# A change to a kernel

A Trainium2 kernel in raw Bass. Each change is traced through the code before it is run; then its result is given, and at the end why.

## The inputs

The reference program's inputs, by name, type and shape:

~~~text
L0_attn_a_hidden_states: float32 [2, 1024, 128]
L0_attn_a_Wq: float32 [128, 256]
L0_attn_a_Wk: float32 [128, 256]
L0_attn_a_Wv: float32 [128, 1024]
L0_attn_a_Wo: float32 [1024, 128]
L0_attn_b_rkv_w: float32 [768, 128]
L0_attn_b_out_w: float32 [128, 256]
L0_attn_b_time_decay: float32 [128]
L0_attn_b_time_first: float32 [128]
L0_attn_b_time_decay_rev: float32 [128]
L0_attn_b_time_first_rev: float32 [128]
L0_ffn_wqkv: float32 [2, 128, 1536]
L0_ffn_q_scale: float32 [2, 64]
L0_ffn_k_scale: float32 [2, 64]
L0_ffn_wo: float32 [2, 512, 128]
L0_ffn_ln_g: float32 [2, 128]
L0_ffn_ln_b: float32 [2, 128]
L0_ffn_w1: float32 [2, 128, 682]
L0_ffn_b1: float32 [2, 682]
L0_ffn_w2: float32 [2, 341, 128]
L0_ffn_b2: float32 [2, 128]
~~~

## The kernel

This version passes the check below. Parts that the changes do not touch are left out, as marked.

~~~python
import math
from contextlib import ExitStack
import numpy as np
import concourse.bass as bass
from concourse import mybir
B, N, D = 2, 1024, 128
P = 128
NT = N // P
TOK = B * N
CH = 512
NCH = TOK // CH
LN_EPS = 1e-5
AH, AF, AV = 16, 16, 64
HG = 4
# ... lines 15 to 17 left out
DEPTH, HEADS, DH, WIN = 2, 8, 64, 64
INNER = HEADS * DH
HID = int(D * 4 * 2 / 3)
HC = [(c * P, min(P, HID - c * P)) for c in range(-(-HID // P))]
NG = DEPTH * NT
# ... lines 23 to 25 left out
F32 = mybir.dt.float32
# ... lines 27 to 30 left out
COL_LN_G, COL_LN_B, COL_B2, COL_B1 = 0, DEPTH, 2 * DEPTH, 3 * DEPTH
COL_R = COL_B1 + DEPTH * 2 * len(HC)
COLS = COL_R + 4
GELU_SET = "gelu_and_others"
EXP_SET = "natural_log_exp_and_others"
def shape_constants():
    ident = np.eye(P, dtype=np.float32)
    mean = np.full((P, P), 1.0 / D, np.float32)
    m, n = np.arange(P)[:, None], np.arange(P)[None, :]
    causal = (m <= n).astype(np.float32)
    weight = np.full((P, P), 2.0, np.float32)
    weight[9::9, 0] = 1.0
    for h in range(HG):
        weight[32 * h:32 * h + 27:9, 1] = 1.0
    square = np.stack([ident, ident - mean, mean, weight, causal], axis=1)
    q, k = np.arange(WIN)[:, None], np.arange(WIN)[None, :]
# ... lines 47 to 56 stand in the diff
    freqs = (t[:, None] * inv_freq[None, :]).astype(np.float32)
    freqs = np.concatenate([freqs, freqs], axis=-1).astype(np.float64)
    base = ((half + 0.4 * DH) / (1.4 * DH)).astype(np.float32)
    power = ((t - N // 2) / float(WIN // 2)).astype(np.float32)
    scale = base[None, :].astype(np.float64) ** power[:, None].astype(np.float64)
    scale = np.concatenate([scale, scale], axis=-1)
    sign = np.where(np.arange(DH) < DH // 2, -1.0, 1.0)
    cos, sin = np.cos(freqs), np.sin(freqs) * sign
    rot = np.stack([cos * scale * QK_SCALE, cos / scale, sin * scale * QK_SCALE, sin / scale])
    rot = rot.reshape(4, NT, P, DH).transpose(2, 0, 1, 3).astype(np.float32)
    return (np.ascontiguousarray(square), np.ascontiguousarray(mask.astype(mybir.dt.np(BF16))),
            ident.astype(mybir.dt.np(BF16)), np.ascontiguousarray(rot))
def build(nc, t_in, out):
    nc.disable_value_cache = True
    ctx = ExitStack()
    with ctx:
# ... lines 73 to 75 left out
            if isinstance(value, int) and value <= 0:
                return
            eng.wait_ge(s, value)
        bank = ctx.enter_context(nc.psum_tensor("bank", [P, 8, CH], F32))
        ps = [bank[:, i, :] for i in range(8)]
        def sb(name, shape, dt=F32, stack=None):
            return (stack or ctx).enter_context(nc.sbuf_tensor(name, shape, dt))
        xT = sb("xT", [P, B, N])
        y0 = sb("y0", [P, B, 1 + N])
        square = sb("square", [P, 5, P])
        identB = sb("identB", [P, P], BF16)
        ident, centre, mean, weight, causal = (square[:, k, :] for k in range(5))
        cols = sb("cols", [P, COLS])
        eps_col = sb("eps_col", [P, 3])
# ... lines 90 to 96 stand in the diff
        ld_x, ld_const = sem("ld_x"), sem("ld_const")
        ld_tab, ld_qkv, tab_done = sem("ld_tab"), sem("ld_qkv"), sem("tab_done")
        set_up, x_turned, x_in = sem("set_up"), sem("x_turned"), sem("x_in")
        ln_added, ln_centred, ln_squared = sem("ln_added"), sem("ln_centred"), sem("ln_squared")
        ln_var, ln_logged, ln_scaled, ln_done = (sem("ln_var"), sem("ln_logged"), sem("ln_scaled"),
                                                 sem("ln_done"))
        st = sem("stored")
        def y0_chunk(c):
            b, h = divmod(c * CH, N)
            return y0[:, b, 1 + h:1 + h + CH]
        def x_chunk(c):
            b, h = divmod(c * CH, N)
            return xT[:, b, h:h + CH]
        def ln_tensor(pe, n):
# ... lines 111 to 156 left out
        x_ready = [lambda e, c: e.wait_ge(x_in, c + 1),
                   lambda e, c: e.wait_ge(a_x, 2 * B * NHG),
                   lambda e, c: e.wait_ge(ln_added, c + 1),
                   lambda e, c: e.wait_ge(r_x, c + 1)]
        def load_first(sp):
            for c in range(NCH):
                sp.dma_start(x_tok[:, 4 * c:4 * c + 4, :],
                             t_in["x"].rearrange("b (t p) d -> p (b t) d", p=P)[:, 4 * c:4 * c + 4, :])\
                    .then_inc(ld_x, 16)
                if c == 0:
                    sp.dma_start(square[:, :, :], t_in["square"]).then_inc(ld_const, 16)
                    sp.dma_start(identB[:, :], t_in["identB"]).then_inc(ld_const, 16)
                    sp.dma_start(cols[:, :], t_in["cols"]).then_inc(ld_const, 16)
# ... lines 170 to 176 stand in the diff
                        .then_inc(ld_tab, 16)
            sp.dma_start(wqkv[:, :, :], t_in["wqkv"].rearrange("l p n -> p l n")).then_inc(ld_qkv, 16)
        def set_constants(pool):
            pool.memset(eps_col[:, 0:1], LN_EPS).then_inc(set_up, 1)
            pool.memset(eps_col[:, 1:2], 0.5 * math.log(SS_SHIFT)).then_inc(set_up, 1)
            pool.memset(eps_col[:, 2:3], 1.0).then_inc(set_up, 1)
            pool.memset(y0[:, :, 0:1], 0.0).then_inc(set_up, 1)
        def scale_tables(pool):
            pool.wait_ge(ld_tab, 16 * (3 + 2 * DEPTH))
            HF = DH // 2
            for l in range(DEPTH):
                for k in range(2):
                    for i, lo, hi, g0 in ((k, 0, DH, 0), (2 + k, 0, HF, HF), (2 + k, HF, DH, 0)):
                        t_ = rot[:, l, i, :, lo:hi]
                        pool.tensor_tensor(t_, t_, gains[:, k, l, g0:g0 + hi - lo].unsqueeze(1)
                                           .to_broadcast([P, NT, hi - lo]), ALU.mult).then_inc(tab_done, 1)
# ... lines 193 to 199 left out
        def copy_input(act):
            act.wait_ge(set_up, 4)
# ... lines 202 to 204 left out
        with ExitStack() as s0:
            x_tok = sb("x_tok", [P, TOK // P, D], stack=s0)
        start = dict(load_first=load_first, load_tables=load_tables, set_constants=set_constants,
                     scale_tables=scale_tables, turn_input=turn_input, copy_input=copy_input)
        linear_attention(nc, t_in, sb, sem, bank, ps, dram, xT, y0, ident, causal, weight, eps_col,
                         a_x, at_least, y0_chunk, ln_done, lambda eng: normalise(0, eng), start)
        F = ffn_sems(sem)
        def run_ffn(call, n):
            ffn(nc, t_in, sb, ps, F, call, y0, y_done, ident, centre, mean, identB, eps_col, cols, at_least,
                wqkv, mask, rot, ld_tab, ld_qkv, tab_done,
                lambda eng: normalise(n, eng))
        run_ffn(0, 1)
        rwkv(nc, t_in, sb, sem, bank, ps, xT, y0, cols, r_x,
             lambda eng: normalise(2, eng), lambda eng, c: eng.wait_ge(ln_done, 2 * NCH + c + 1))
        run_ffn(1, 3)
        store_out(nc, sb, sem, ps, out, xT, ident, st, add_stream,
                  lambda e, c: e.wait_ge(ln_added, NCH + c + 1))
def store_out(nc, sb, sem, ps, out, xT, ident, st, add_stream, x_ready):
    turned, copied = sem("out_turned"), sem("out_copied")
    with ExitStack() as stack:
        o_tok = sb("o_tok", [P, TOK // P, D], stack=stack)
# ... lines 226 to 253 left out
def linear_attention(nc, t_in, sb, sem, bank, ps, parts, xT, y0, ident, causal, weight, eps_col,
                     a_x, at_least, y0_chunk, ln_done, normalise, start):
    NV = AV + 1
    XF, XE, REACH = 1 + AF, 1 + AF + (1 + AF) // 2, 1 + (1 + AF) // 2
    XM, REST = P // REACH, 32
    PARTS_OF = ((0, XM), (XM, XF))
    PAIR, HALF = 2, P // 2
    NIT = B * NHG
    ALL = NIT * NT
    ld_w, ld_wo = sem("a_ld_w"), sem("a_ld_wo")
# ... lines 264 to 286 left out
    with ExitStack() as stack:
        def s(name, shape, dt=F32):
            return sb(name, shape, dt, stack)
# ... lines 290 to 329 left out
        def features(eng, main, rest_, x, done):
            lead = [list(d) for d in x.ap][:-1]
            for out, (lo, hi) in zip((main, rest_), PARTS_OF):
                own = x[:, :, lo:hi].unsqueeze(3).to_broadcast([P, HG, hi - lo, REACH])
                reach = bass.AP(tensor=x.tensor, offset=x.offset + lo, ap=[*lead, [1, hi - lo], [1, REACH]])
                out = out[:, :, 0:(hi - lo) * REACH].rearrange("p h (i d) -> p h i d", d=REACH)
                last = eng.tensor_tensor(out, own, reach, ALU.mult)
            last.then_inc(done, 1)
        with ExitStack() as early:
            part = sb("part", [P, 4, 3, 2, CH], BF16, early)
            rest = sb("rest", [P, 2, CH], F32, early)
            NQK = 4 * NCH
            with nc.Block() as block:
                @block.sync
                def _(sp):
# ... lines 345 to 351 left out
                    sp.dma_start(wqk[:, 0, :], t_in["a_wq"]).then_inc(ld_w, 16)
                    sp.dma_start(wqk[:, 1, :], t_in["a_wk"]).then_inc(ld_w, 16)
                    sp.dma_start(wv[:, :], t_in["a_wv"]).then_inc(ld_w, 16)
# ... lines 355 to 447 left out
        with nc.Block() as block:
            @block.sync
            def _(sp):
                sp.dma_start(wo[:, :, :], t_in["a_wo"].rearrange("(c p) n -> p c n", p=P)).then_inc(ld_wo, 16)
# ... lines 452 to 479 left out
            def _(pe):
                def scores(n):
# ... lines 482 to 485 left out
                    for h in range(HG):
                        last = pe.matmul(score_bank[n % 2][:, h * P:(h + 1) * P],
                                         k_stack[0:KROWS, s_ % 2, h, j * P:(j + 1) * P],
                                         q_stack[0:KROWS, s_ % 2, h, j * P:(j + 1) * P],
                                         start=True, stop=True, skip_group_check=True)
                    last.then_inc(scored, 1)
                def own_tile(n):
# ... lines 493 to 495 left out
                    for h in range(HG):
                        for r in range(0, P, HALF):
                            last = pe.matmul(y_of(h)[r:r + HALF], sq_diag[:, n % 2, h, r:r + HALF],
                                             values[:, j, hg * HG + h, :],
                                             start=(h % PAIR == 0), stop=(j == 0), skip_group_check=True)
                    if j == 0:
                        last.then_inc(y_summed, 1)
                def earlier_tiles(n):
# ... lines 504 to 509 left out
                    side = i % 2
                    st = state[:, (keys_with(n - 1) - 1) % 2]
                    for h in range(HG):
                        for r in range(0, P, HALF):
                            pe.matmul(y_of(h)[r:r + HALF], f_main[:, side, h, r:r + HALF], st[:, h, :],
                                      start=False, stop=False, skip_group_check=True)
                    pe.wait_ge(f_rest_out, i)
                    for r in range(0, P, HALF):
                        for p in range(PAIR):
                            rows = slice(p * HALF, (p + 1) * HALF)
                            last = pe.matmul(bank[r:r + HALF, 2 + p, 0:PAIR * NV], f_rest[rows, side, r:r + HALF],
                                             st[rows, HG:HG + PAIR, :].rearrange("p h e -> p (h e)"),
                                             start=False, stop=True, skip_group_check=True)
                    last.then_inc(y_summed, 1)
                def update(n):
# ... lines 525 to 530 left out
                    for h in range(HG):
                        for r in range(0, P, HALF):
                            pe.matmul(state_bank[r:r + HALF, h * NV:(h + 1) * NV],
                                      feat_k[:, made % 2, h, r:r + HALF], values[:, j, hg * HG + h, :],
                                      start=(j == 0 and h == 0), stop=(j == NT - 2), skip_group_check=True)
                    for h in range(HG):
                        at = (HG + h % PAIR) * NV
                        last = pe.matmul(state_bank[REST * h:REST * (h + 1), at:at + NV],
                                         rest_k[:, made % 2, h, :], values[:, j, hg * HG + h, :],
                                         start=False, stop=(j == NT - 2), skip_group_check=True)
# ... lines 541 to 561 left out
                def output(g, c):
                    if g < 0:
                        return
                    s_, half = divmod(g, 2)
                    if c == 0:
                        pe.wait_ge(ld_wo, 16)
                        pe.wait_ge(y_copied, s_ * NT + (half + 1) * (NT // 2))
                        at_least(pe, a_x, g)
                    last = pe.matmul(out_bank, wo[:, 2 * (s_ % NHG) + c, :],
                                     y_feat[:, c, half * CH:(half + 1) * CH], start=(c == 0), stop=(c == 1))
# ... lines 572 to 655 left out
            def _(dve):
                def mask_own(n):
# ... lines 658 to 661 left out
                    dve.scalar_tensor_tensor(sq_diag[:, n % 2], sq[:, n % 2], 1.0,
                                             causal.unsqueeze(1).to_broadcast([P, HG, P]),
# ... lines 664 to 673 left out
                def normalise_tile(n):
# ... lines 675 to 682 left out
                    dve.tensor_tensor(y_tok[:, n % 2].rearrange("p (a h e) -> p a h e", a=2, h=PAIR),
                                      yb[:, :, :, 0:AV], zr.unsqueeze(3).to_broadcast([P, 2, PAIR, AV]), ALU.mult)\
                        .then_inc(y_out, 1)
                def add_heads(g):
                    s_, half = divmod(g, 2)
                    dve.wait_ge(heads_out, g + 1)
                    dst = xT[:, s_ // NHG, half * CH:(half + 1) * CH]
# ... lines 690 to 693 left out
                for n in range(ALL):
                    s_, j, hg = place(n)
                    mask_own(n + 1)
                    last = n == ALL // B - 1
                    if not last:
                        query_features(n + 2)
                    if j == 7:
                        add_heads(2 * s_)
                    if j == 3 and s_:
                        add_heads(2 * s_ - 1)
                    normalise_tile(n)
                    if last:
                        for v in range(1, UNITS_B, 2):
                            take_tokens(dve, 1, v, token_bank[v % 4])
# ... lines 708 to 714 stand in the diff
    return {n: sem("f_" + n) for n in names}
def ffn(nc, t_in, sb, ps, S, call, y0, y_done, ident, centre, mean, identB, eps_col, cols, at_least,
        wqkv, mask, rot, ld_tab, ld_qkv, tab_done, normalise):
    G0 = call * NG
    with ExitStack() as stack:
# ... lines 720 to 725 stand in the diff
        h = s("h", [P, 2, B, P])
        qk_sq = s("qk_sq", [P, 2 * INNER])
        ss = s("ss", [P, B, 3, 2 * HEADS])
        qk_scale = s("qk_scale", [P, B, 2 * HEADS])
        rot_a = s("rot_a", [P, B, 2 * INNER])
        rot_b = s("rot_b", [P, B, 2 * INNER])
        v_nat = s("v_nat", [P, 2, B, INNER])
        v_mix = s("v_mix", [P, 2, B, INNER])
        qT = s("qT", [P, 2, B, HEADS // 2, P])
        kT = s("kT", [P, 2, B, HEADS // 2, P])
        neg_max = s("neg_max", [P, B, 2, HEADS // 2])
        prob = s("prob", [P, B, HEADS, P])
        p_sum = s("p_sum", [P, B, HEADS])
# ... lines 739 to 754 left out
        sim_bank = ps[3:5]
# ... lines 756 to 758 left out
        HORDER = (1, 2, 0)
# ... lines 760 to 764 left out
            with eng.Fori(2, NG // 2) as pair:
                stage(eng.snap(pair * 2), 0, True, True, True, True)
                stage(eng.snap(pair * 2 + 1), 1, True, True, True, True)
            stage(NG, 0, False, True, True, True)
            stage(NG + 1, 1, False, False, True, True)
            stage(NG + 2, 0, False, False, False, True)
        def run(on, *calls):
            if on:
                for f, *args in calls:
                    f(*args)
        def known(eng, value):
            return value if isinstance(value, int) else eng.snap(value)
        def cap(value, most):
            return min(value, most) if isinstance(value, int) else value
# ... lines 779 to 785 stand in the diff
                   var_log=1, var_inv=1, normed=1, affine=1, hid_mm=3, gelu_done=3, hid_done=3, w2_done=1)
        def mixed(eng, g, par):
            if isinstance(g, int) and g < 0:
                return
            w(eng, f"v_mixed_{par}", g * 16 + (32 if par == 0 else 16))
        with nc.Block() as block:
            @block.sync
            def _(sp):
                def load_wo(l):
                    sp.dma_start(wo[:, :, :], t_in["wo"][l].rearrange("(c p) n -> p c n", p=P))\
                        .then_inc(S["ld_wo"], 16)
                def load_w1(l):
                    sp.dma_start(w1[:, :], t_in["w1"][l]).then_inc(S["ld_w1"], 16)
                def load_w2(l):
                    full = HID // P
                    sp.dma_start(w2[:, 0:full, :], t_in["w2"][l, 0:full * P, :]
                                 .rearrange("(c p) n -> p c n", p=P)).then_inc(S["ld_w2"], 16)
                    sp.dma_start(w2[0:HC[-1][1], full, :], t_in["w2"][l, full * P:HID, :]).then_inc(S["ld_w2"], 16)
# ... lines 804 to 806 left out
                def stage(g, par):
                    w(sp, "v_out", 2 * g + 2)
                    w(sp, "pv_done", 2 * g - 2)
                    for rows, src in ((slice(0, WIN), par), (slice(WIN, P), 1 - par)):
                        sp.dma_start(v_mix[rows, par], v_nat[rows, src]).then_inc(S[f"v_mixed_{par}"], 16)
# ... lines 812 to 818 left out
                sp.wait_ge(S["ld_wo"], 16 * (2 * call + 1))
                load_wo(1)
                w(sp, "hid_mm", 3 * NT)
                sp.wait_ge(S["ld_w1"], 16 * (2 * call + 1))
                load_w1(1)
                w(sp, "w2_done", NT)
                sp.wait_ge(S["ld_w2"], 32 * (2 * call + 1))
# ... lines 826 to 830 left out
            def _(pe):
                def stage(g, par, on1, on2, on3, on4):
                    if on2:
                        g2, par2 = g - 1, 1 - par
                    if on3:
                        g3, par3 = g - 2, par
                    if on4:
                        g4 = g - 3
                    if on1:
                        layer1 = known(pe, g // NT * (3 * INNER))
                    def project(b, parts=(0, 1, 2)):
                        if b == 0:
                            w(pe, "h_in", 2 * g + 2)
                        if 0 in parts:
                            w(pe, "qk_rotated", 2 * g + b)
                        for k in parts:
                            bank = (*qk_bank, v_bank)[k]
                            if k == 2:
                                w(pe, "v_out", 2 * g + b)
                                if b == 0:
                                    w(pe, "normed", g - 2)
                                else:
                                    w(pe, "hid_done", 3 * g - 6)
                            last = pe.matmul(bank[:, :], h[:, par, b, :],
                                             wqkv_flat[:, bass.ds(layer1 + k * INNER, INNER)],
# ... lines 856 to 871 stand in the diff
                            for half in range(2):
                                rows, bank = slice(half * DH, half * DH + DH), sim_bank[half]
                                pe.matmul(bank[0:WIN, o:o + WIN], q[rows, 0:WIN], k_[rows, 0:WIN],
                                          start=False, stop=False, skip_group_check=True)
                                pe.matmul(bank[WIN:P, o:o + P], q[rows, WIN:P], k_[rows, 0:P],
                                          start=False, stop=True, skip_group_check=True)
                                last = pe.matmul(bank[0:WIN, o + WIN:o + P], q[rows, 0:WIN], kp[rows, WIN:P],
                                                 start=False, stop=True, skip_group_check=True)
                                if hh == 3:
                                    last.then_inc(S["sim_done"], 1)
                    def turn_qk(b, m):
                        w(pe, "qk_normed", 2 * m + b + 1)
                        for k in range(2):
                            w(pe, ("p_out_lo", "p_out_hi")[k], 2 * m - 1 + b)
                            w(pe, ("q_out", "k_out")[k], 2 * m + b)
                            for c in range(INNER // P):
                                last = pe.transpose(turn_bank[k][:, c * P:(c + 1) * P],
                                                    rot_a[:, b, k * INNER + c * P:k * INNER + (c + 1) * P], ident)
                            last.then_inc(S["qk_turned"], 1)
                    def turn_p(b, m):
                        w(pe, "p_normed", 2 * m + b + 1)
                        for hd in range(HEADS):
                            if hd % 4 == 0:
                                if b == 1 and on4:
# ... lines 896 to 902 left out
                    def attend(b, m, slot):
# ... lines 904 to 907 left out
                        else:
                            w(pe, "o_out_0", m + 1)
                            if on4:
                                at_least(pe, y_done, G0 + g4 + 1)
                        for pr in range(HEADS // 2):
                            if pr == HEADS // 4:
                                w(pe, "p_out_hi", 2 * m + b + 1)
                            for half, vals in enumerate((v_mix, v_nat)):
                                for sub in range(2):
                                    hd = 2 * pr + sub
                                    last = pe.matmul(
                                        m_bank[sub * DH:(sub + 1) * DH, pr * P + half * WIN:pr * P + (half + 1) * WIN],
                                        vals[:, slot, b, hd * DH:(hd + 1) * DH],
                                        probT[:, b, hd, half * WIN:(half + 1) * WIN],
                                        start=True, stop=True, skip_group_check=True)
                        last.then_inc(S["pv_done"], 1)
                    def out_proj():
                        pe.wait_ge(S["ld_wo"], (g3 // NT + (2 * call + 1)) * 16)
                        w(pe, "o_out_0", g3 + 1)
                        w(pe, "o_out_1", g3 + 1)
                        for c in range(INNER // P):
                            last = pe.matmul(m_bank[:, 0:BP], wo[:, c, :], oT[:, par3, c].rearrange("p b n -> p (b n)"),
                                             start=(c == 0), stop=(c == INNER // P - 1), skip_group_check=True)
                        last.then_inc(S["wo_done"], 1)
                    def take_mean_off():
                        w(pe, "h2_in", 2 * g3 + 2)
                        if on1:
                            w(pe, "v_out", 2 * g + 2)
                        elif on4:
                            w(pe, "hid_done", 3 * g4 + 3)
                        pe.matmul(v_bank[:, BP:2 * BP], centre, h2[:, :, :].rearrange("p b n -> p (b n)"),
                                  start=True, stop=True, skip_group_check=True).then_inc(S["centred"], 1)
                    def variance():
                        w(pe, "squared", g3 + 1)
                        pe.matmul(v_bank[:, 0:BP], mean, c_sq[:, :], start=True, stop=True, skip_group_check=True)\
                            .then_inc(S["var_done"], 1)
                    def hidden(c):
                        w(pe, "affine", g4 + 1)
                        if c == HORDER[0]:
                            pe.wait_ge(S["ld_w1"], (g4 // NT + (2 * call + 1)) * 16)
                        if hid_bank[c] is v_bank:
                            w(pe, "v_out", cap(2 * g4 + 7, 2 * NG))
                        else:
                            k = turn_bank.index(hid_bank[c])
                            w(pe, ("q_out", "k_out")[k], cap(2 * g4 + 5, 2 * NG))
                            w(pe, ("p_out_lo", "p_out_hi")[k], cap(2 * g4 + 3, 2 * NG))
                        c0, m = HC[c]
                        for k in range(2):
                            last = pe.matmul(hid_bank[c][0:m, k * BP:(k + 1) * BP],
                                             w1[:, k * HID + c0:k * HID + c0 + m], hn[:, :],
                                             start=True, stop=True, skip_group_check=True)
                        last.then_inc(S["hid_mm"], 1)
                    def down():
                        w(pe, "hid_done", 3 * g4 + 3)
                        pe.wait_ge(S["ld_w2"], (g4 // NT + (2 * call + 1)) * 32)
                        w(pe, "mid_done", g4 + 1)
                        w(pe, "o_out_0", cap(g4 + 2, NG))
                        for c, (c0, m) in enumerate(HC):
                            last = pe.matmul(m_bank[:, 0:BP], w2[0:m, c, :], hid[0:m, c, :],
                                             start=(c == 0), stop=(c == len(HC) - 1), skip_group_check=True)
                        last.then_inc(S["w2_done"], 1)
                    run(on1, (project, 0))
                    run(on4, *((hidden, c) for c in HORDER))
                    run(on2, (similar, 0))
                    run(on3, (turn_p, 1, g - 2))
                    run(on4, (down,))
                    run(on1, (project, 1))
                    run(on3, (attend, 1, g - 2, par))
                    run(on2, (turn_qk, 1, g - 1))
                    run(on3, (out_proj,))
                    run(on2, (similar, 1))
                    run(on3, (take_mean_off,))
                    run(on2, (turn_p, 0, g - 1))
                    run(on3, (variance,))
                    run(on1, (turn_qk, 0, g))
                    run(on2, (attend, 0, g - 1, 1 - par))
# ... lines 984 to 990 stand in the diff
                def stage(g, par, on1, on2, on3, on4):
                    if on2:
                        g2, par2 = g - 1, 1 - par
                    if on3:
                        g3, par3 = g - 2, par
                    if on4:
                        g4 = g - 3
                        cols_b1 = [known(act, g4 // NT * (2 * len(HC)) + (COL_B1 + len(HC) + c)) for c in HORDER]
                    def square_qk(b):
                        w(act, "ss_in", 2 * g + b)
                        for k in range(2):
                            w(act, "qk_done", 4 * g + 2 * b + k + 1)
                            act.activation(qk_sq[:, k * INNER:(k + 1) * INNER], qk_bank[k][:, :], ACT.Square)\
                                .then_inc(S["qk_squared"], 1)
                    def norms(b, g):
                        w(act, "ss_clipped", 2 * g + b + 1)
                        act.activation(ss[:, b, 2, :], ss[:, b, 1, :], ACT.Ln, scale=SS_SHIFT).then_inc(S["ss_log"], 1)
                        w(act, "ss_log", 2 * g + b + 1)
# ... lines 1009 to 1011 left out
                    def softmax(b, halves):
                        w(act, "p_turned", 4 * g2 + 2 * b - 2)
                        w(act, "sum_inv", 2 * g2 + b - 1)
                        for half in halves:
                            w(act, "max_done", 4 * g2 + 2 * b + half + 1)
                            for hh in range(4):
                                hd = 2 * hh + half
                                last = act.activation(prob[:, b, hd, :], sim_bank[half][:, hh * P:(hh + 1) * P],
                                                      ACT.Exp, bias=neg_max[:, b, half, hh:hh + 1],
# ... lines 1021 to 1033 left out
                    def copy_qk(b, m, slot):
                        w(act, "qk_turned", 4 * m + 2 * b + 1)
                        w(act, "sim_done", 4 * m - 6 + 2 * b)
# ... lines 1037 to 1039 left out
                        w(act, "sim_done", 4 * m - 2 + 2 * b)
# ... lines 1041 to 1047 left out
                    def gelu(i):
                        c = HORDER[i]
# ... lines 1050 to 1052 left out
                        act.activation(gel[0:m, i, :], hid_bank[c][0:m, BP:2 * BP], ACT.Gelu,
                                       bias=cols[0:m, bass.ds(cols_b1[i], 1)]).then_inc(S["gelu_done"], 1)
# ... lines 1055 to 1060 left out
                    run(on4, (act.preload_act_table_set, GELU_SET), (gelu, 0), (gelu, 1), (gelu, 2))
                    run(on3, (copy_o,))
                    run(on4, (act.preload_act_table_set, EXP_SET))
                    run(on2, (norms, 1, g - 1))
                    run(on3, (copy_p, 1, g - 2))
                    run(on2, (softmax, 0, (0, 1)))
                    run(on1, (square_qk, 1))
                    run(on2, (copy_qk, 1, g - 1, 1 - par))
                    run(on1, (norms, 0, g))
                    run(on3, (square_centred,))
                    run(on2, (copy_p, 0, g - 1))
                    run(on3, (inverse_std,))
                    run(on2, (softmax, 1, (0, 1)))
                    run(on1, (copy_qk, 0, g, par))
# ... lines 1075 to 1077 left out
            def _(dve):
                def shifted(eng, out, buf, at, s_):
                    eng.tensor_copy(out[0:D // 2], buf[0:D // 2, :, bass.ds(at + 1, P)]).then_inc(s_, 1)
                    eng.tensor_copy(out[D // 2:D], buf[D // 2:D, :, bass.ds(at, P)]).then_inc(s_, 1)
                def stage(g, par, on1, on2, on3, on4):
                    if on2:
                        g2, par2 = g - 1, 1 - par
                    if on1:
                        at1 = known(dve, g % NT * P)
                        tab1 = known(dve, g // NT * (4 * NT * DH) + g % NT * DH)
                    if on4:
                        g4 = g - 3
                        at4 = known(dve, g4 % NT * P + 1)
                        col_g, col_b, col_b2 = (known(dve, g4 // NT + c) for c in (COL_LN_G, COL_LN_B, COL_B2))
                        cols_b1 = [known(dve, g4 // NT * (2 * len(HC)) + (COL_B1 + c)) for c in HORDER]
                    if on3:
                        g3, par3 = g - 2, par
                        at3 = known(dve, g3 % NT * P)
                        at3_1 = known(dve, at3 + 1)
                    def take_in():
                        at_least(dve, y_done, G0 + g - 3)
                        w(dve, "qkv_done", 2 * g - 2)
                        shifted(dve, h[:, par], y0, at1, S["h_in"])
                    def copy_values(b):
                        w(dve, "qkv_done", 2 * g + b + 1)
                        w(dve, "pv_done", 2 * g - 3 + b)
                        if b == 0:
                            mixed(dve, g - 1, 1 - par)
                        dve.tensor_copy(v_nat[:, par, b, :], v_bank[:, :]).then_inc(S["v_out"], 1)
                    def rotate(b, k):
                        if k == 0:
                            w(dve, "qk_turned", 4 * g + 2 * b - 2)
                        w(dve, "qk_squared", 4 * g + 2 * b + k + 1)
                        x = qk_bank[k][:, :].rearrange("p (h d) -> p h d", d=DH)
                        ra = rot_a[:, b, k * INNER:(k + 1) * INNER].rearrange("p (h d) -> p h d", d=DH)
                        rb = rot_b[:, b, k * INNER:(k + 1) * INNER].rearrange("p (h d) -> p h d", d=DH)
                        HF = DH // 2
                        def tab(i, lo, hi):
                            return rot_flat[:, bass.ds(tab1 + (i * NT * DH + lo), hi - lo)]\
                                .unsqueeze(1).to_broadcast([P, HEADS, hi - lo])
# ... lines 1118 to 1122 left out
                    def norms(b, g):
                        w(dve, "qk_squared", 4 * g + 2 * b + 2)
                        w(dve, "ss_log", 2 * g + b - 1)
                        dve.tensor_reduce(ss[:, b, 0, :], qk_sq[:, :].rearrange("p (h d) -> p h d", d=DH),
                                          AX.X, ALU.add).then_inc(S["ss_in"], 1)
                        w(dve, "ss_in", 2 * g + b + 1)
                        dve.tensor_scalar(ss[:, b, 1, :], ss[:, b, 0, :], 1e-24, None, ALU.max)\
                            .then_inc(S["ss_clipped"], 1)
                    def maxima(b):
                        for half in range(2):
                            w(dve, "sim_done", 4 * g2 + 2 * b + half + 1)
                            dve.tensor_reduce(neg_max[:, b, half, :],
                                              sim_bank[half][:, :].rearrange("p (h n) -> p h n", n=P),
# ... lines 1136 to 1147 left out
                    def add_attention():
                        w(dve, "wo_done", g3 + 1)
                        at = bass.ds(at3_1, P)
# ... lines 1151 to 1156 left out
                    def normalise_mid():
# ... lines 1158 to 1162 left out
                        dve.tensor_scalar(hn[:, :], normed[:, :], cols[:, bass.ds(col_g, 1)],
                                          cols[:, bass.ds(col_b, 1)], ALU.mult, ALU.add).then_inc(S["affine"], 1)
                    def gate(i):
                        c = HORDER[i]
# ... lines 1167 to 1170 left out
                        dve.scalar_tensor_tensor(hid[0:m, c, :], hid_bank[c][0:m, 0:BP],
                                                 cols[0:m, bass.ds(cols_b1[i], 1)],
                                                 gel[0:m, i, :], ALU.add, ALU.mult).then_inc(S["hid_done"], 1)
                    def give_out():
                        w(dve, "h_in", cap(2 * g4 + 4, 2 * NG))
                        w(dve, "w2_done", g4 + 1)
                        at = bass.ds(at4, P)
                        dve.scalar_tensor_tensor(y0[:, :, at], m_bank[:, 0:BP].rearrange("p (b n) -> p b n", b=B),
                                                 cols[:, bass.ds(col_b2, 1)], y1[:, :, at], ALU.add, ALU.add)\
                            .then_inc(y_done, 1)
                    run(on1, (take_in,))
                    run(on4, (normalise_mid,))
                    run(on2, (norms, 1, g - 1))
                    run(on3, (invert_sums, 1, g - 2))
                    run(on1, (copy_values, 0), (rotate, 0, 0))
                    run(on4, (gate, 0), (gate, 1), (gate, 2))
                    run(on1, (rotate, 0, 1))
                    run(on2, (maxima, 0))
                    run(on4, (give_out,))
                    run(on3, (copy_p, 1, g - 2))
                    run(on1, (norms, 0, g))
                    run(on2, (invert_sums, 0, g - 1))
                    run(on3, (copy_o,))
                    run(on1, (copy_values, 1), (rotate, 1, 0))
                    run(on3, (add_attention,))
# ... lines 1196 to 1207 stand in the diff
                            .then_inc(S["qk_summed"], 1)
                    def scale_qk(b, g):
                        w(pool, "qk_summed", 2 * g + b + 1)
                        w(pool, "qk_inv", 2 * g + b + 1)
                        pool.tensor_tensor(rot_a[:, b, :].rearrange("p (h d) -> p h d", d=DH),
                                           rot_b[:, b, :].rearrange("p (h d) -> p h d", d=DH),
                                           qk_scale[:, b, :].unsqueeze(2).to_broadcast([P, 2 * HEADS, DH]), ALU.mult)\
                            .then_inc(S["qk_normed"], 1)
                    def scale_probs(b, m):
                        w(pool, "sum_inv", 2 * m + b + 1)
# ... lines 1218 to 1223 stand in the diff
                    run(on2, (scale_probs, 0, g - 1))
                    run(on1, (scale_qk, 0, g), (sum_halves, 1))
# ... lines 1226 to 1232 stand in the diff
    HALVES = N // CH
    R, K, V = range(3)
    MOST = 40.0
    def pair(k):
        return bank[:, 2 * k:2 * k + 2, :]
    home = {(K, 0): 0, (K, 1): 1, (V, 0): 2, (R, 0): 3, (R, 1): 3, (R, 2): 3, (R, 3): 3, (K, 2): 0, (V, 1): 2,
            (K, 3): 1, (V, 2): 2, (V, 3): 2}
    groups = list(home)
    names = """ld_w ld_out projected const_in max_scanned apart clipped kept_in first_in gate_in values_new values_old
        den_scanned num_scanned bot_in top_in gated log_in inv_in mixed out_done""".split()
    S = {n: sem("r_" + n) for n in names}
    with ExitStack() as stack:
        def s(name, shape, dt=F32):
            return sb("r_" + name, shape, dt, stack)
# ... lines 1247 to 1267 left out
        with nc.Block() as block:
            @block.sync
            def _(sp):
                sp.dma_start(w_in[:, :], t_in["r_w"]).then_inc(S["ld_w"], 16)
                sp.dma_start(w_out[:, :, :], t_in["r_out"].rearrange("(c p) n -> p c n", p=P))\
# ... lines 1273 to 1341 left out
            def _(dve):
                normalise(dve)
                def stage_a(q):
                    d, k = q % 2, in_time(K, q)
                    wait_projected(dve, K, q)
                    dve.tensor_tensor_scan(mx[:, q % 2, 1:1 + N], decay[:, d:d + 1].to_broadcast([P, N]), k,
# ... lines 1348 to 1427 left out
def _columns(inputs):
    cols = np.zeros((P, COLS), np.float32)
    for at, name in ((COL_LN_G, "L0_ffn_ln_g"), (COL_LN_B, "L0_ffn_ln_b"), (COL_B2, "L0_ffn_b2")):
        cols[:, at:at + DEPTH] = np.asarray(inputs[name]).T
    b1 = np.asarray(inputs["L0_ffn_b1"]).reshape(DEPTH, 2, HID)
    for l in range(DEPTH):
# ... lines 1434 to 1436 left out
    for n, name in enumerate(("time_decay", "time_first", "time_decay_rev", "time_first_rev")):
        cols[:, COL_R + n] = np.asarray(inputs["L0_attn_b_" + name])
    return cols
def kernel(**inputs):
# ... lines 1441 to 1443 left out
    arrays = {k: np.ascontiguousarray(inputs[v]) for k, v in _NAMES.items()}
    arrays["cols"] = _columns(inputs)
    arrays["r_w"] = np.ascontiguousarray(np.asarray(inputs["L0_attn_b_rkv_w"]).T)
    arrays["r_out"] = np.ascontiguousarray(np.asarray(inputs["L0_attn_b_out_w"]).T)
    arrays.update(zip(("square", "mask", "identB", "rot"), shape_constants()))
    t_in = {k: nc.dram_tensor(f"in_{k}", a.shape, mybir.dt.from_np(a.dtype), kind="ExternalInput").ap()
            for k, a in arrays.items()}
    out = nc.dram_tensor("out", (B, N, D), F32, kind="ExternalOutput").ap()
    build(nc, t_in, out)
    r = run_bass_kernel_spmd(nc, [{f"in_{k}": a for k, a in arrays.items()}], core_ids=[0])
    return r.results[0]["out"]
~~~

## The check

Each version is built for the chip and then run in the instruction-level simulator with its race detector on. The run must end, and the outputs must be finite and agree with the reference within bounds. A version can fail by a data race, a semaphore race, a deadlock, NaN or inf, wrong values, a read of memory that it has not written, or a refusal by the build. The simulator fills memory that was never written with NaN and refuses most reads of bytes that still belong to an earlier tile.

## Change 1, to the kernel above

~~~diff
--- before.py
+++ after.py
@@ -47,10 +47,8 @@
     own = np.where(k <= q, 0.0, NEG)
     prev = np.where(k >= q, 0.0, NEG)
     none = np.full((WIN, WIN), NEG)
-    mask = np.zeros((P, NT, P), np.float32)
-    for t in range(NT):
-        mask[:WIN, t] = np.concatenate([own, prev if t else none], axis=1)
-        mask[WIN:, t] = np.concatenate([prev, own], axis=1)
+    mask = np.concatenate([none, *([prev] * (NT - 1)), own, prev, own], axis=1)
+    mask = np.concatenate([mask, mask], axis=0)
     half = np.arange(0, DH, 2, dtype=np.float32)
     inv_freq = (1.0 / np.float32(10000.0) ** (half / np.float32(DH))).astype(np.float32)
     t = np.arange(N, dtype=np.float32)
@@ -90,7 +88,7 @@
         ln_sqr = sb("ln_sqr", [P, 2, CH])
         ln_inv = sb("ln_inv", [P, 2, CH])
         wqkv = sb("wqkv", [P, DEPTH, 3 * INNER])
-        mask = sb("mask", [P, NT, P], BF16)
+        mask = sb("mask", [P, (NT + 3) * WIN], BF16)
         rot = sb("rot", [P, DEPTH, 4, NT, DH])
         gains = sb("gains", [P, 2, DEPTH, DH])
         dram = nc.dram_tensor("parts_dram", [2, 3, AH * AF, TOK], BF16, kind="Internal").ap()
@@ -170,7 +168,7 @@
         def load_tables(sp):
             sp.dma_start(rot[:, 0], t_in["rot"]).then_inc(ld_tab, 16)
             sp.dma_start(rot[:, 1], t_in["rot"]).then_inc(ld_tab, 16)
-            sp.dma_start(mask[:, :, :], t_in["mask"]).then_inc(ld_tab, 16)
+            sp.dma_start(mask[:, :], t_in["mask"]).then_inc(ld_tab, 16)
             for l in range(DEPTH):
                 for k, name in enumerate(("q_scale", "k_scale")):
                     sp.dma_start(gains[:, k, l, :], t_in[name][l:l + 1, :].to_broadcast([P, DH]))\
@@ -708,7 +706,7 @@
                         query_features(n + 2)
                 add_heads(2 * NIT - 1)
 def ffn_sems(sem):
-    names = """ld_wo ld_w1 ld_w2 set_up h_in qk_done qkv_done qk_squared v_out v_mixed_0 v_mixed_1 ss_in ss_clipped ss_log
+    names = """ld_wo ld_w1 ld_w2 set_up edge_in h_in qk_done qkv_done qk_squared v_out v_mixed_0 v_mixed_1 ss_in ss_clipped ss_log
         qk_inv qk_rotated qk_summed qk_normed qk_turned q_out k_out sim_done max_done exp_done sum_inv p_normed
         p_turned p_out_lo p_out_hi pv_done o_out_0 o_out_1 wo_done mid_done h2_in centred squared var_done
         var_log var_inv normed affine hid_mm gelu_done hid_done w2_done""".split()
@@ -720,6 +718,8 @@
         def s(name, shape, dt=F32):
             return sb(f"{name}_{call}", shape, dt, stack)
         y1 = s("y1", [P, B, 1 + N])
+        upper = s("upper", [P, 2, P], BF16)
+        lower = mask[:, (NT + 1) * WIN:(NT + 3) * WIN]
         wo = s("wo", [P, INNER // P, D])
         w1 = s("w1", [P, 2 * HID])
         w2 = s("w2", [P, len(HC), D])
@@ -779,7 +779,7 @@
         def w(eng, name, value):
             total = G0 * PER[name] + value
             at_least(eng, S[name], total)
-        PER = dict(h_in=2, qk_done=4, qkv_done=2, qk_squared=4, v_out=2, v_mixed_0=16, v_mixed_1=16, ss_in=2, ss_clipped=2, ss_log=2,
+        PER = dict(edge_in=1, h_in=2, qk_done=4, qkv_done=2, qk_squared=4, v_out=2, v_mixed_0=16, v_mixed_1=16, ss_in=2, ss_clipped=2, ss_log=2,
                    qk_inv=2, qk_rotated=2, qk_summed=2, qk_normed=2, qk_turned=4, q_out=2, k_out=2, sim_done=4,
                    max_done=4, exp_done=4, sum_inv=2, p_normed=2, p_turned=4, p_out_lo=2, p_out_hi=2, pv_done=2,
                    o_out_0=1, o_out_1=1, wo_done=1, mid_done=1, h2_in=2, centred=1, squared=1, var_done=1,
@@ -856,16 +856,20 @@
                                              start=True, stop=True)
                             last.then_inc(S["qkv_done" if k == 2 else "qk_done"], 1)
                     def similar(b):
-                        t = g2 % NT
                         w(pe, "q_out", 2 * g2 + b + 1)
                         w(pe, "k_out", 2 * g2 + b + 1)
-                        off = t * P
                         w(pe, "exp_done", 4 * g2 + 2 * b)
+                        w(pe, "edge_in", g2 + 1)
                         for half in range(2):
-                            pe.matmul(sim_bank[half][:, :].rearrange("p (h n) -> p h n", h=4), identB[:, :],
-                                      mask.rearrange("p t n -> p (t n)")[:, bass.ds(off, P)].unsqueeze(1)
-                                      .to_broadcast([P, 4, P]),
-                                      start=True, stop=False, skip_group_check=True)
+                            for side in range(2):
+                                rows = slice(side * WIN, side * WIN + WIN)
+                                first = side == half
+                                to = slice(0, WIN) if first else slice(WIN, P)
+                                pe.matmul(sim_bank[half][to, :].rearrange("p (h n) -> p h n", h=4),
+                                          identB[rows, rows],
+                                          (upper[rows, par2, :] if first else lower[rows, :])
+                                          .unsqueeze(1).to_broadcast([WIN, 4, P]),
+                                          start=True, stop=False, skip_group_check=True)
                         for hh in range(4):
                             o = hh * P
                             q, k_, kp = qT[:, par2, b, hh], kT[:, par2, b, hh], kT[:, 1 - par2, b, hh]
@@ -984,7 +988,7 @@
                 normalise(pe)
                 pe.wait_ge(ld_qkv, 16)
                 pe.wait_ge(ld_tab, 16 * (3 + 2 * DEPTH))
-                pe.wait_ge(S["set_up"], 3 * (call + 1))
+                pe.wait_ge(S["set_up"], 4 * (call + 1))
                 slots(pe, stage)
             @block.scalar
             def _(act):
@@ -1196,12 +1200,19 @@
                     run(on1, (rotate, 1, 1))
                     run(on2, (copy_p, 0, g - 1), (maxima, 1))
                 normalise(dve)
-                dve.wait_ge(S["set_up"], 3 * (call + 1))
+                dve.wait_ge(S["set_up"], 4 * (call + 1))
                 dve.wait_ge(tab_done, 6 * DEPTH)
                 slots(dve, stage)
             @block.gpsimd
             def _(pool):
                 def stage(g, par, on1, on2, on3, on4):
+                    if on2:
+                        g2, par2 = g - 1, 1 - par
+                        own_t = known(pool, g2 % NT * WIN)
+                    def edge():
+                        w(pool, "sim_done", 4 * g2 - 4)
+                        pool.tensor_copy(upper[:, par2, WIN:P], mask[:, bass.ds(own_t, WIN)])\
+                            .then_inc(S["edge_in"], 1)
                     def sum_halves(b):
                         w(pool, "qk_rotated", 2 * g + b + 1)
                         pool.tensor_tensor(rot_b[:, b, :], rot_a[:, b, :], rot_b[:, b, :], ALU.add)\
@@ -1218,6 +1229,7 @@
                         pool.tensor_tensor(prob[:, b], prob[:, b],
                                            p_inv[:, b, :].unsqueeze(2).to_broadcast([P, HEADS, P]), ALU.mult)\
                             .then_inc(S["p_normed"], 1)
+                    run(on2, (edge,))
                     run(on3, (scale_probs, 1, g - 2))
                     run(on2, (scale_qk, 1, g - 1))
                     run(on1, (sum_halves, 0))
@@ -1226,7 +1238,10 @@
                 pool.memset(kT[:, 1], 0.0).then_inc(S["set_up"], 1)
                 pool.memset(v_nat[:, 1], 0.0).then_inc(S["set_up"], 1)
                 pool.memset(y1[:, :, 0:1], 0.0).then_inc(S["set_up"], 1)
-                pool.wait_ge(S["set_up"], 3 * (call + 1))
+                pool.wait_ge(ld_tab, 16 * (3 + 2 * DEPTH))
+                pool.tensor_copy(upper[:, :, 0:WIN], mask[:, NT * WIN:(NT + 1) * WIN].unsqueeze(1)
+                                 .to_broadcast([P, 2, WIN])).then_inc(S["set_up"], 1)
+                pool.wait_ge(S["set_up"], 4 * (call + 1))
                 slots(pool, stage)
 def rwkv(nc, t_in, sb, sem, bank, ps, xT, y0, cols, r_x, normalise, y_ready):
     NSEQ = 2 * B
~~~

### Trace

1. Inventory, in diff order.
   - `shape_constants`: `mask` becomes [128, 704], 11 blocks of 64 columns.
   - SBUF `mask`: [P, (NT+3)*WIN] bf16, with a two-dimensional load on `ld_tab`.
   - `ffn_sems`: new `edge_in`. Per call there is a new tile `upper` [P,2,P] bf16 and a view `lower` of `mask`.
   - `PER`: `edge_in=1`.
   - `similar`: four 64x64 mask matmuls replace two 128x128 ones, into `sim_bank` (`ps[3:5]`), with a wait on `edge_in`.
   - The PE, DVE and Pool waits on `set_up` go from 3 to 4 per call.
   - Pool: `edge` first in each stage that has `on2`, plus a set-up copy into `upper` behind a `ld_tab` wait.

2. Mask layout. `[none, *([prev] * (NT - 1)), own, prev, own]` has 1+7+3 = 11 blocks: 0 none, 1 to 7 prev, 8 own, 9 prev, 10 own. `lower` starts at (8+1)*64 = 576 and ends at 704, so it is [prev, own], the old rows 64 to 127. The set-up copy takes 512 to 576, own, into both slots of `upper`. `edge` copies block `g2 % NT`: t=0 gives none, t=1 to 7 give prev. At g2=8, the first tile of the second layer, the offset is 0 again, so none. The last, g2=15, reads 448 to 512, still prev. The second `concatenate` repeats everything in rows 64 to 127, so either row half can be the source.

3. Does each mask matmul put the right block in the right place?
   - half 0, side 0: rows 0:64, `upper`, to partitions 0:64.
   - half 0, side 1: rows 64:128, `lower`, to 64:128.
   - half 1, side 0: rows 0:64, `lower`, to 64:128.
   - half 1, side 1: rows 64:128, `upper`, to 0:64.

   `identB[rows, rows]` is a 64x64 identity in each case. Both operands start at the same partition, and outputs start at 0 or 64. K=64, M=64, and 4*128 = 512 fp32 columns fill one bank exactly. The score matmuls already use these row and column starts. Values and shapes agree.

4. Accumulation bits. Each mask matmul has `start=True` over a whole bank on 64 partitions. The Trainium skill's PSUM page says the clear covers the bank times the quadrants written. So the start on 64:128 leaves the bits of 0:64 set. The score matmuls with `start=False` then add in both halves: `bank[0:WIN, o:o + WIN]`, `bank[WIN:P, o:o + P]` and the third block cover all 128 columns of each head. All are added onto mask values.

5. `edge_in` counts. The producer is `edge`, +1 for each stage with `on2`. The printed end, `stage(NG, 0, False, True, ...)` then `stage(NG + 1, 1, False, False, ...)`, makes g2=15 the last, provided the left-out opening stages turn `on2` on at g=1. That gives 16 a call, matching `G0 * PER[name]` with G0=16. PE waits for g2+1: 1 at g2=0, 17 at call 1. One engine increments, so no other increment can meet the wait.

6. Can `edge` overwrite a slot still being read? At g2=2 it rewrites the slot of g2=0, waiting for `sim_done` at 4*2-4 = 4. `similar(0)` and `similar(1)` of g2=0 give two increments each, on the last matmul of each bank, behind the mask reads. The tensor page states that matmuls end in program order, so 4 implies all four sets of mask reads are over. At g2=15 the wait is 56, which is g2=13 complete. At g2=0 the value is negative: call 0 skips it, and call 1 waits for 64-4 = 60, already reached. The slot is safe.

7. First reads. The left half of `upper` is written after `pool.wait_ge(ld_tab, 16 * (3 + 2 * DEPTH))`, 112, which still counts two `rot` loads, one mask load and four gains. That copy is the fourth `set_up`, and PE waits for 4*(call+1). The right half comes under `edge_in`. `lower` is covered by PE's own `ld_tab` wait. Pool also waits for `set_up` itself before its slots. Every byte has a writer before its reader.

8. Leftover `set_up` waits. Sync reads the zeroed `v_nat[..., 1]`, but only behind `v_out` at 2, from DVE, which has waited for 4*(call+1). Lines 812 to 818 and 1075 to 1077 are left out; a wait there cannot be judged.

9. Could `edge` at the head of Pool's stage close a cycle? Pool stage g needs `similar(1)` of g2-2, in PE stage g-2. That needs `qk_normed` from `scale_qk` in Pool stage g-2. PE's `similar(0)` at stage g needs Pool through stage g-1; the remaining items there, `scale_qk(0)` and `sum_halves(1)`, depend on projections and on ScalarE and DVE work of stage g-1. All edges point backward.

10. Legality on Pool. `edge` is a bf16 SBUF-to-SBUF `tensor_copy` with a snapped column offset, 64 columns and no PSUM operand. It writes columns 64:128; the set-up copy writes 0:64. `own_t` is set only under `on2`, and `edge` runs only under `on2`. The growth is small: `mask` shrinks by 640 bytes a partition and `upper` adds 512.

11. Row tiles in one bank. Does anything order the (row 64, column 64) mask write to bank 3, partitions 64:128, before the score write there from row tile 0? The PSUM page warns of a collision when different row tiles write one bank and quadrant at once. Call the mask matmuls m1 (0,0), m2 (64,64), m3 (0,64), m4 (64,0). The score matmul into bank 3's lower half uses tile (0,64), so it follows m3 on that tile, and m3 ends after m2 in program order. Bank 4 mirrors this: its lower-half score matmul, on (64,64), is issued after the bank 3 one that follows m3.

12. Correction to step 11: m1 and m2 can themselves overlap in bank 3 from different row tiles. Their quadrants are disjoint. The measured collision is per bank and quadrant, whereas AWS's quoted sentence speaks of the whole bank. On the measured rule this is clean; a detector applying the wider rule would object. This risk stays open.

13. Cross-engine access to the banks. The `exp_done` wait at 4*g2+2b still precedes the mask writes, so ScalarE's reads of the previous scores are over. Those reads follow `neg_max`, so DVE's maxima are over too.

14. Weighing. Values, counts, initialisation and slot reuse close. The riskiest access is the lower mask block from the opposite row tile; the in-order matmul end and the tile shared with m3 order the same-quadrant writes. The forecast is a pass, and a bank conflict report is the main alternative.

Verdict before the run: it passes the check (chance of passing: 66 in 100).

### Result

The version failed with a data race.

~~~text
PsumBankConflict: PSUM bank conflict (core 0): PE WRITE(bank) and the earlier PE WRITE(bank) both use PSUM bank 3, partitions 64-95, and nothing orders them: the earlier instruction is PE instruction #2667 and engine PE is only synchronized with PE instructions through #2662. PSUM collision: two Tensor Engine matmuls from different row tiles (stationary operands at SBUF partitions 64 and 0, tiling mode 64x64) write the same PSUM bank quadrant (partitions 64-127 and 64-127) without ordering. The PE array runs different row tiles of one tiling mode concurrently; on trn2 this is NRT error 1004 (PSUM_COLLISION) at 4 or more fp32 columns per matmul and silently wrong sums at 1-2 columns.
Prior Instruction I-6224 :  PE Matmult out=[dt.float32@bank_set+263680:[[4096, 64], [1, 512]]] in=[dt.bfloat16@mask_set+45632:[[704, 64], [0, 4], [1, 128]], dt.bfloat16@identB_set+8256:[[128, 64], [1, 64]]] start_tensor_calc=True stop_tensor_calc=False tile_size=(64, 64) tile_position=(64, 64) 
Current Instruction I-6228 :  PE Matmult out=[dt.float32@bank_set+263680:[[4096, 64], [1, 128]]] in=[dt.float32@kT_0_set:[[2048, 64], [1, 128]], dt.float32@qT_0_set+64:[[2048, 64], [1, 64]]] start_tensor_calc=False stop_tensor_calc=True tile_size=(64, 64) tile_position=(0, 64) 
~~~

## Trying a fix

Step 11 of the trace raised this pair of writes and wrongly cleared it. The earlier write, I-6224, is the mask matmul for half 0, side 1: `mask_set+45632` is 64*704+576, row 64 of `lower`, and the tile is (64, 64). I-6228 is the first `hh`, half 0 score matmul into `bank[WIN:P, o:o + P]`, on tile (0, 64). Both write bank 3, partitions 64-127, from different row tiles. In-order ends do not keep them from overlapping, and the matmul on (0, 64) between them waits for nothing on (64, 64). The line `rows = slice(side * WIN, side * WIN + WIN)` sets this off; bank 4 has the mirrored clash. Without a completion wait or an explicit drain, each quadrant of these two banks needs one row tile. Scores must read `half * DH`, so the mask rows must follow `half`, with `side` choosing only the output half.

~~~diff
--- before.py
+++ after.py
@@ -863,6 +863,6 @@
                         for half in range(2):
                             for side in range(2):
-                                rows = slice(side * WIN, side * WIN + WIN)
-                                first = side == half
+                                rows = slice(half * WIN, half * WIN + WIN)
+                                first = side == 0
                                 to = slice(0, WIN) if first else slice(WIN, P)
                                 pe.matmul(sim_bank[half][to, :].rearrange("p (h n) -> p h n", h=4),
~~~

Bank 3 now takes masks and scores only from row 0, bank 4 only from row 64, so queue order suffices in each, also between the two `similar` calls. `upper` and `lower` hold the same values in both row halves, and `identB[rows, rows]` stays an identity, so masks are unchanged. Counts and space do not move. The remaining risk is a fault in later stages or the second call that this early stop hid, such as an unseen `set_up` wait. Chance of passing: 88 in 100.

The patched version passed the check.

The run confirms that one row tile per bank, for masks and scores alike, clears the report, and that nothing it hid fails the check; the patched version was not run on a chip. This cures the fault in both banks and adds no wait. The four 64-row mask matmuls, `upper` and `edge` all stay. The forecast's remaining risk, a `set_up` wait among the left-out lines, did not show.

## Why change 1 failed

The rule stands in the message and on the Trainium skill's PSUM page: different row tiles of one tiling mode may not write one bank quadrant unless software orders them. Before the change each mask matmul spanned all 128 rows (`identB[:, :]`), so it was not another 64x64 row tile beside the scores. A chip is exposed: the page measures error 1004 at four or more fp32 columns, and this score matmul writes 128. Whether this spacing overlaps in time was not run.

The trace in hindsight. Step 11 closed the pair with "so it follows m3 on that tile, and m3 ends after m2 in program order". In-order ends are not synchronization between row tiles: the Trainium skill's TensorE page has matmuls in distinct row groups run concurrently. Listing each bank quadrant's writers by `rows` would have shown the change of row tile, with every wait of `similar` standing before the first mask matmul.

Step 11's last sentence is weaker still. In bank 4's lower half, m3 comes from row 0 and the score matmul from row 64, the same hazard.

Step 12 left open the overlap of m1 and m2 on disjoint quadrants. The reported conflict is not that pair, and in the patched version both mask matmuls of a bank use one row tile. Step 14 repeats step 11's error. Step 10 speaks of a small growth, but its own numbers, 640 bytes less and 512 more, make 128 bytes less a partition; this has no part in the failure.

To carry over. When a full-height matmul is split into 64-row ones, list for each PSUM bank and quadrant the stationary operand's start partition of every writer, later accumulating matmuls included. Two row tiles of one tiling mode there need a completion wait or an explicit drain between them, since program order on the PE queue is not accepted as one.
